# A change to a kernel

A Trainium2 kernel in raw Bass. Each change is traced through the code before it is run; then its result is given, and at the end why.

## The inputs

The reference program's inputs, by name, type and shape:

~~~text
x: float32 [3125, 256]
src: int32 [53125]
dst: int32 [53125]
edge_attr_10: float32 [53125, 10]
edge_attr_4: float32 [53125, 4]
L0_gnn_Wq: float32 [256, 256]
L0_gnn_bq: float32 [256]
L0_gnn_Wk: float32 [256, 256]
L0_gnn_bk: float32 [256]
L0_gnn_Wv: float32 [256, 256]
L0_gnn_bv: float32 [256]
L0_gnn_Ws: float32 [256, 256]
L0_gnn_bs: float32 [256]
L0_mix_Wqkv: float32 [1536, 256]
L0_mix_Wout: float32 [256, 512]
L0_mix_bout: float32 [256]
L0_ffn_gate_w: float32 [256, 8]
L0_ffn_gate_b: float32 [8]
L0_ffn_w1: float32 [8, 256, 1024]
L0_ffn_b1: float32 [8, 1024]
L0_ffn_w2: float32 [8, 1024, 256]
L0_ffn_b2: float32 [8, 256]
L1_gnn_w_00_0: float32 [64, 64]
L1_gnn_w_11_0: float32 [64, 64]
L1_gnn_w_01_1: float32 [64, 64]
L1_gnn_w_10_1: float32 [64, 64]
L1_gnn_fc_w1: float32 [10, 64]
L1_gnn_fc_w2: float32 [64, 1]
L1_mix_Wq: float32 [256, 256]
L1_mix_bq: float32 [256]
L1_mix_Wk: float32 [256, 256]
L1_mix_bk: float32 [256]
L1_mix_Wv: float32 [256, 256]
L1_mix_bv: float32 [256]
L1_mix_Wfc: float32 [256, 256]
L1_mix_bfc: float32 [256]
L1_ffn_W_gat: float32 [256, 16]
L1_ffn_att_src: float32 [4, 4]
L1_ffn_att_dst: float32 [4, 4]
L1_ffn_b_gat: float32 [16]
L1_ffn_ln_gamma: float32 [16]
L1_ffn_ln_beta: float32 [16]
L1_ffn_W1: float32 [4, 256, 512]
L1_ffn_b1: float32 [4, 512]
L1_ffn_W2: float32 [4, 512, 256]
L1_ffn_b2: float32 [4, 256]
L1_ffn_edge_index: int32 [2, 32768]
~~~

## The kernel

This version passes the check below. Parts that the changes do not touch are left out, as marked.

~~~python
import itertools
from contextlib import ExitStack
import concourse.bass as bass
from concourse import mybir
from concourse.bass import ds
F32 = mybir.dt.float32
I32 = mybir.dt.int32
BF = mybir.dt.bfloat16
ALU = mybir.AluOpType
ACT = mybir.ActivationFunctionType
AX = mybir.AxisListType
P = 128
N = 3125
D = 256
NB = (N + P - 1) // P
# ... lines 16 to 21 left out
NONODE = NPAD
E1 = 53125
C1 = (E1 + P - 1) // P
U = 8
T1 = C1 + NB - 1
G1 = (T1 + P - 1) // P
H1 = 8
EG = 32768
CG = EG // P
C2 = (CG + NB + U - 1) // U * U
# ... lines 32 to 44 left out
MH = 16
DH = 64
# ... lines 47 to 74 left out
def wide(ap, shape):
    return ap.to_broadcast(shape)
def make_constants(nc, k):
    with Scope(nc) as s:
        made = s.sem("constants_made")
        with nc.Block(no_gpsimd_drain=True) as block:
            @block.gpsimd
            def _(pool):
# ... lines 83 to 92 left out
                nc.gpsimd.iota(k.head_i[:, :], [[-1, H1]], base=H1, channel_multiplier=1).then_inc(made, 1)
# ... lines 94 to 97 left out
                nc.gpsimd.affine_select(out=k.step_mask[:, :], in_=k.step_mask[:, :], compare_op=ALU.is_gt, fill=0.0,
                                        base=1, pattern=[[-H1, 2 * U]], channel_multiplier=1).then_inc(made, 1)
                nc.gpsimd.affine_select(out=k.head_row[:, :], in_=k.head_row[:, :], compare_op=ALU.not_equal, fill=1.0,
                                        base=0, pattern=[[0, 2 * U], [-1, H1]], channel_multiplier=1).then_inc(made, 1)
                pool.wait_ge(made, 12)
                nc.gpsimd.affine_select(out=k.step_mask[:, :], in_=k.step_mask[:, :], compare_op=ALU.is_gt, fill=0.0,
                                        base=H1, pattern=[[H1, 2 * U]], channel_multiplier=-1).then_inc(made, 1)
# ... lines 105 to 112 left out
            def _(dve):
                v = nc.vector
                dve.wait_ge(made, 16)
                v.tensor_scalar(k.head_i[:, :], k.head_i[:, :], H1 - 1, None, ALU.bitwise_and).then_inc(made, 1)
# ... lines 117 to 123 left out
class Steps:
    def __init__(self, nc, s, k, name, pairs, chunks, groups, e):
        self.nc, self.k, self.pairs, self.chunks, self.groups, self.e = nc, k, pairs, chunks, groups, e
        row = s.sb(name + "last_i", [1, max(chunks, groups * P)], I32)
# ... lines 128 to 273 left out
def segment_softmax(nc, k, name, groups, heads, score, valid, starts, ends, scale, x1, xnT):
    J = groups * heads // 4
    with Scope(nc) as s:
# ... lines 277 to 292 left out
        with nc.Block(no_gpsimd_drain=True) as block:
# ... lines 294 to 326 left out
            def _(act):
# ... lines 328 to 330 left out
                nc.scalar.activation(x[:, :, :, :], x[:, :, :, :], ACT.Exp, scale=scale).then_inc(gone, 1)
# ... lines 332 to 500 left out
def normed_block(nc, k, act, b, slot, sem):
    nc.scalar.activation(slot, k.X[:, ds(b, 1), :].rearrange("p b d -> p (b d)"), ACT.Identity,
                         bias=k.shift[:, ds(b, 1)], scale=k.rstd[:, ds(b, 1)]).then_inc(sem, 1)
AT_COUNT, AT_CUTS, AT_MARK = 1, 5, 11
def project0(nc, k, pj, q_parts, kv_tab, pairs, e):
    PER = 5
    LASTT = NB // B5 - 1
    with Scope(nc) as s:
# ... lines 509 to 512 left out
        kv = s.sb("p0_kv", [P, B5, MH, DH])
# ... lines 514 to 533 left out
        with nc.Block(no_gpsimd_drain=True) as block:
            @block.scalar
            def _(act):
# ... lines 537 to 540 left out
                def turn(i, last=False):
                    for j in range(B5):
# ... lines 543 to 547 left out
                        nc.scalar.activation(kv[:, j, 0:K8, :], ps_m[:, 0:K8, :], ACT.Copy).then_inc(k_kept, 1)
# ... lines 549 to 590 left out
            def _(pe):
# ... lines 592 to 597 left out
                def product(j):
                    for q in range(4):
                        ins = nc.tensor.matmul(dots[:, q, :], kv[:, j, 8 + 2 * q:10 + 2 * q, :].rearrange("p h d -> p (h d)"),
                                               kv[:, j, 2 * q:2 * q + 2, :].rearrange("p h d -> p (h d)"),
# ... lines 602 to 644 left out
            def _(dve):
                v = nc.vector
                v.memset(zero[:, :], 0.0).then_inc(zeroed, 1)
                v.memset(kv[:, B5 - 1], 0.0).then_inc(zeroed, 1)
# ... lines 649 to 664 left out
                def turn(i, first=False, last=False):
                    c = Chain(dve, chain, i * (PER * B5))
                    for j in range(B5):
                        b = i * B5 + j
                        if not first:
# ... lines 670 to 683 left out
                        c.link(v.tensor_tensor(kv[:, j, K8:MH, :], ps_m[:, K8:MH, :], wide(st[:, 2, 0:K8].unsqueeze(2), [P, K8, DH]), ALU.mult))
# ... lines 685 to 705 left out
                turn(0, first=True)
# ... lines 707 to 744 left out
def blocks_of(nc, engine, e, i):
    def loaded(row):
        return nc.values_load_multi_w_load_instructions(
            row, engines=(engine,), min_val=0, max_val=NB - 1,
# ... lines 749 to 753 left out
Q4 = U // 2
B16 = 2 * U
RING = 8
AHEAD = 12
def attention(nc, k, e, q_parts, kv_tab, acc):
    HD = D // H1
    W = D + H1
    SCALE = float(HD ** -0.5)
    halves, duos = T1 // Q4, T1 // 2
    batches = -(-T1 // B16)
    NHOT, NEDGE, NROW = 4, 3, 4
    with Scope(nc) as s:
        kv = s.sb("at_kv", [P, RING * Q4, 2 * D + H1])
        rel_row = s.sb("at_rel_row", [P, NROW, Q4 * P], BF)
        away_n = s.sb("at_away_n", [P, Q4 * P], BF)
        away_e = s.sb("at_away_e", [P, Q4, P])
        hot_n = s.sb("at_hot_n", [P, NHOT, Q4 * P], BF)
        hot_e = s.sb("at_hot_e", [P, NEDGE, Q4, P])
        nothing = s.sb("at_nothing", [P, W], BF)
        first_hot = s.sb("at_first_hot", [P, 2])
        score = s.sb("at_score", [P, 2, B16, H1])
        below = s.sb("at_below", [P, B16, H1])
        flags = s.sb("at_flags", [P, 2, 2, P])
        link = s.sb("at_link", [H1, 2, 2, B16])
        runs = s.sb("at_runs", [P, 2, P])
        corner = s.sb("at_corner", [P, 2, B16])
        ends = s.sb("at_ends", [H1, 2, 36])
        pick = s.sb("at_pick", [P, 2, B16])
        enter = s.sb("at_enter", [P, 2])
        fall = s.sb("at_fall", [H1, 2])
        fade = s.sb("at_fade", [H1, 2])
        fade_diag = s.sb("at_fade_diag", [H1, H1])
        shrink = s.sb("at_shrink", [P, H1])
# ... lines 787 to 790 left out
        corners, entering, fading = ps_t[0:H1, 256:256 + 2 * B16], ps_t[:, 320:356], ps_t[:, 384:384 + H1]
        fwd, bwd = runs[:, 0, :], runs[:, 1, :]
        got = [s.sem(f"at_got{h}") for h in range(RING)]
        rowed = [s.sem(f"at_rowed{h}") for h in range(NROW // 2)]
        flagged = [s.sem(f"at_flagged{h}") for h in range(2)]
        (cleared, away, hotted, built, firsted, asked, multiplied, reduced, scored, turned, chain, cornered, crossed, linked, spread, maxed,
         fell, faded, squared, spanned, rescaled, returned, diffed, exped, weighted, summed, added) = (
            s.sem("at_" + q) for q in (
                "cleared", "away", "hotted", "built", "firsted", "asked", "multiplied", "reduced", "scored", "turned", "chain", "cornered",
                "crossed", "linked", "spread", "maxed", "fell", "faded", "squared", "spanned", "rescaled", "returned", "diffed", "exped",
                "weighted", "summed", "added"))
        weighed = s.sem("at_weighed")
        def slot(hh):
            return slice(hh % RING * Q4, hh % RING * Q4 + Q4)
        def halves_of(j):
            return list(range(4 * j, min(4 * j + 4, halves))) if 0 <= j < batches else []
# ... lines 807 to 823 stand in the diff
                        pool.wait_ge(multiplied, (t - AHEAD) // 2)
# ... lines 825 to 832 stand in the diff
                    if 2 * d >= halves:
                        return
                    if d >= NROW // 2:
                        sp.wait_ge(hotted, 2 * d - NROW + 2)
                    h = d % (NROW // 2)
                    sp.dma_start(rel_row[:, 2 * h:2 * h + 2, :].rearrange("p h n -> p (h n)"),
                                 wide(e.rel_rows[d * U:(d + 1) * U, :].rearrange("t e -> (t e)").rearrange("(a n) -> a n", a=1),
                                      [P, U * P])).then_inc(rowed[h], 16)
                for d in range(2):
                    rows(d)
                for j in range(batches):
                    rows(2 * j + 2)
                    if j >= 2:
                        sp.wait_ge(maxed, j - 1)
                    sp.dma_start(flags[:, j % 2].rearrange("p x e -> p (x e)"),
                                 wide(e.flags_tab[j * B16:(j + 1) * B16].rearrange("t x e -> t (x e)").unsqueeze(1),
                                      [B16, H1, 2 * P])).then_inc(flagged[j % 2], 16)
                    sp.dma_start(link[:, j % 2], wide(e.link_tab[:, j * B16:(j + 1) * B16].unsqueeze(0), [H1, 2, B16]),
                                 allow_slow_non_contiguous=True).then_inc(flagged[j % 2], 16)
                    rows(2 * j + 3)
            @block.scalar
            def _(act):
                a = nc.scalar.activation
                made = [0]
                def node_hot(hh):
                    if hh >= halves:
                        return
                    act.wait_ge(rowed[hh // 2 % (NROW // 2)], 16 * (hh // NROW + 1))
                    if hh:
                        act.wait_ge(hotted, hh)
                    if hh >= NHOT:
                        act.wait_ge(asked, 2 * (hh - NHOT) + 2)
                    a(away_n[:, :], rel_row[:, hh % NROW, :], ACT.Abs, bias=k.neg_col[:, :]).then_inc(away, 1)
                    made[0] += 1
                    act.wait_ge(away, made[0])
                    a(hot_n[:, hh % NHOT, :], away_n[:, :], ACT.Relu, bias=k.ones[:, 0:1], scale=-1.0).then_inc(hotted, 1)
                def first(j):
                    if j >= batches:
# ... lines 871 to 874 left out
                    a(first_hot[:, j % 2:j % 2 + 1], hot_n[:, 4 * j % NHOT, 0:1], ACT.Copy).then_inc(firsted, 1)
                def edge_hot(hh):
                    if hh >= halves:
                        return
                    if hh:
                        act.wait_ge(built, hh)
                    for u in range(Q4):
                        a(away_e[:, u, :], k.count_row[:, 0:P], ACT.Abs, bias=e.rel[:, hh * Q4 + u:hh * Q4 + u + 1], scale=-1.0).then_inc(away, 1)
                    made[0] += Q4
                    act.wait_ge(away, made[0])
# ... lines 885 to 890 stand in the diff
                for x in range(4, 8):
                    node_hot(x)
                for j in range(batches):
                    if j:
                        act.wait_ge(fell, j)
                        a(fade[:, j % 2:j % 2 + 1], fall[:, j % 2:j % 2 + 1], ACT.Exp, scale=SCALE).then_inc(faded, 1)
                    act.wait_ge(diffed, j + 1)
                    for x, hh in enumerate(halves_of(j)):
                        act.wait_ge(got[hh % RING], 16 * Q4 * (hh // RING + 1))
# ... lines 900 to 906 stand in the diff
                    node_hot(4 * j + 10)
                    edge_hot(4 * j + 4)
                    node_hot(4 * j + 11)
            @block.tensor
            def _(pe):
                where = {}
                def fetch(dd):
                    if dd >= duos:
                        return
                    i = dd // Q4
                    if dd % Q4 == 0:
# ... lines 918 to 923 left out
                    for u in range(2):
                        t = 2 * dd + u
                        b = where[i][Q4 * u + dd % Q4]
                        for n in range(3):
                            ins = nc.tensor.matmul(ps_q[dd % 3][:, u, :], hot_n[:, t // Q4 % NHOT, t % Q4 * P:(t % Q4 + 1) * P],
                                                   q_parts[:, ds(b, 1), n, :].rearrange("p a d -> p (a d)"), start=(n == 0), stop=(n == 2))
                    ins.then_inc(asked, 1)
                def attend(j, *xs):
                    for x in xs:
                        p = j * U + x
                        if j < 0 or p >= duos:
                            continue
                        if p >= 2:
                            pe.wait_ge(added, p - 1)
# ... lines 938 to 944 stand in the diff
                            t = 2 * p + u
                            if u == 0:
                                to = ps_a[p % 2][:, 0, 0:W]
                            else:
                                r = nc.s_assert_within(where[p // Q4][U + p % Q4], 0, 1,
                                                       skip_runtime_bounds_check_because="a step's block is its neighbour's or the next one")
                                to = ps_a[p % 2][:, ds(r, 1), 0:W].rearrange("p a w -> p (a w)")
                            nc.tensor.matmul(to, hot_e[:, t // Q4 % NEDGE, t % Q4, :], kv[:, t % (RING * Q4), D:2 * D + H1],
                                             start=(u == 0), stop=(u == 1), skip_group_check=True).then_inc(summed, 1)
                        if p % Q4 == Q4 - 1:
                            del where[p // Q4]
                for x in range(4):
                    fetch(x)
                for j in range(batches + 1):
# ... lines 959 to 970 left out
                    if j < batches:
# ... lines 972 to 974 left out
                    if j < batches:
# ... lines 976 to 985 left out
                        if j:
                            pe.wait_ge(squared, j)
                            nc.tensor.matmul(fading, k.ones[0:H1, :], fade_diag[:, :], start=True, stop=True).then_inc(spanned, 1)
            @block.vector
            def _(dve):
# ... lines 991 to 993 left out
                def load(i):
                    if 0 <= i < T1 // U:
                        base[i] = nc.values_load_multi_w_load_instructions(
                            e.step_row[0:1, i, 0:Q4], engines=(mybir.EngineType.DVE,), min_val=0, max_val=NB - 1,
                            skip_runtime_bounds_check_because="build_steps clamps every block to 0..NB-1")[1]
                def multiply(dd):
                    if dd >= duos:
                        return
                    hh, o = dd // 2, slot(dd // 2).start + dd % 2 * 2
                    dve.wait_ge(got[hh % RING], 16 * Q4 * (hh // RING + 1))
                    dve.wait_ge(asked, dd + 1)
                    rows = kv[:, o:o + 2, 0:D]
                    v.tensor_tensor(rows, rows, ps_q[dd % 3][:, :, :], ALU.mult).then_inc(multiplied, 1)
                def reduce(S, x):
                    if x >= len(S):
                        return
                    hh = S[x]
                    dve.wait_ge(multiplied, 2 * hh + 2)
                    v.tensor_reduce(score[:, hh // 4 % 2, x * Q4:(x + 1) * Q4, :],
                                    kv[:, slot(hh), 0:D].rearrange("p u (h d) -> p u h d", d=HD), AX.X, ALU.add).then_inc(reduced, 1)
                def weight(A, x):
                    if x >= len(A):
                        return
                    hh = A[x]
                    dve.wait_ge(exped, hh + 1)
                    rows = kv[:, slot(hh), D:2 * D].rearrange("p u (h d) -> p u h d", d=HD)
                    v.tensor_tensor(rows, rows, wide(kv[:, slot(hh), 2 * D:2 * D + H1].unsqueeze(3), [P, Q4, H1, HD]),
                                    ALU.mult).then_inc(weighted, 1)
                def add(j, x):
# ... lines 1023 to 1028 left out
                    to = acc[:, ds(base[p // Q4][p % Q4], 2), :]
                    v.tensor_tensor(to, to, ps_a[p % 2][:, :, 0:W], ALU.add).then_inc(added, 1)
                def rescale(j):
                    if j < 1 or j >= batches:
# ... lines 1033 to 1038 left out
                    wide_row = acc[:, ds(b, 1), 0:D].rearrange("p a (h d) -> p (a h) d", d=HD)
                    row = acc[:, ds(b, 1), D:W].rearrange("p a h -> p (a h)")
                    v.scalar_tensor_tensor(out=row, in0=shrink[:, :], scalar=1.0, in1=row, op0=ALU.add, op1=ALU.mult).then_inc(cleared, 1)
                    v.scalar_tensor_tensor(out=wide_row, in0=wide(shrink[:, :].unsqueeze(2), [P, H1, HD]), scalar=1.0, in1=wide_row,
# ... lines 1043 to 1051 left out
                for j in range(batches + 1):
                    S, A, i, at = halves_of(j), halves_of(j - 1), j - 1, U * j
                    last = j == batches
# ... lines 1055 to 1061 left out
                    if 1 <= i < batches:
# ... lines 1063 to 1078 left out
                    if not last and j:
                        v.tensor_copy(ends[:, h, 0:1], ends[:, 1 - h, B16:B16 + 1]).then_inc(cleared, 1)
                    reduce(S, 3)
                    if not last:
                        dve.wait_ge(reduced, S[-1] + 1)
                        v.tensor_tensor(x, x, wide(e.hole[:, j * B16:(j + 1) * B16].unsqueeze(2), [P, B16, H1]), ALU.add).then_inc(scored, 1)
                    add(i, 6)
                    add(i, 7)
                    if not last:
# ... lines 1088 to 1091 left out
                        v.tensor_tensor(corner[:, :, :], wide(runs.rearrange("p a e -> p (a e)")[:, P - 1:P + 1].unsqueeze(2), [P, 2, B16]),
                                        wide(k.step_mask[:, :].unsqueeze(1), [P, 2, B16]), ALU.mult).then_inc(cornered, 1)
                    if not last:
# ... lines 1095 to 1097 left out
                        v.tensor_tensor_scan(ends[:, h, 1:B16 + 1], link[:, h, 0, :], corners[:, 0:B16], ends[:, h, 0:1], ALU.add, ALU.max)
                        c.link(v.tensor_tensor_scan(ends[:, h, B16 + 1:2 * B16 + 1][:, ::-1], link[:, h, 1, ::-1], corners[:, B16:2 * B16][:, ::-1],
# ... lines 1100 to 1103 left out
                        c.link(v.tensor_tensor(pick[:, :, :], entering.rearrange("p (a t) -> p a t", t=18)[:, :, 0:B16],
                                               wide(k.step_mask[:, :].unsqueeze(1), [P, 2, B16]), ALU.mult))
# ... lines 1106 to 1108 left out
                        if j:
                            v.tensor_scalar(fall[:, h:h + 1], ends[:, h, 0:1], ends[:, h, B16 + 1:B16 + 2], 0.0, ALU.subtract,
# ... lines 1111 to 1113 left out
                        v.tensor_tensor(below[:, :, :], x, by_max.rearrange("p (t h) -> p t h", h=H1), ALU.subtract).then_inc(diffed, 1)
                        if j:
                            dve.wait_ge(faded, j)
                            v.scalar_tensor_tensor(out=fade_diag[:, :], in0=wide(fade[:, h:h + 1], [H1, H1]), scalar=-1.0,
                                                   in1=k.ident[0:H1, 0:H1], op0=ALU.add, op1=ALU.mult).then_inc(squared, 1)
                dve.wait_ge(added, duos)
def combine0(nc, k, acc, stats):
    with Scope(nc) as s:
# ... lines 1122 to 1125 left out
        rd = s.sb("c0_rd", [P, NB, H1])
# ... lines 1127 to 1129 left out
        HD = D // H1
        with nc.Block(no_gpsimd_drain=True) as block:
# ... lines 1132 to 1169 left out
            def _(dve):
# ... lines 1171 to 1175 left out
                c.link(v.tensor_scalar(rd[:, :, :], acc[:, 0:NB, D:D + H1], 1e-30, None, ALU.max))
# ... lines 1177 to 1180 left out
                def turn(i, last=False):
                    c = Chain(dve, chain, i * (3 * B5) + 2)
                    for j in range(B5):
                        b = i * B5 + j
                        xb = k.X[:, ds(b, 1), :].rearrange("p a d -> p (a d)")
                        ab = acc[:, ds(b, 1), 0:D].rearrange("p a (g d) -> p (a g) d", d=HD)
                        if not (last and j == B5 - 1):
                            keep(b + 1, (j + 1) % B5)
                        c.link(v.tensor_tensor(ab, ab, wide(rd[:, ds(b, 1), :].rearrange("p a g -> p (a g)").unsqueeze(2), [P, H1, HD]), ALU.mult))
# ... lines 1190 to 1220 left out
def experts0(nc, k, a, x0, buf, out_buf, pairs, pair, place_i):
    FC = FE // P
    TC = [(q * P, min(P, CAP - q * P)) for q in range((CAP + P - 1) // P)]
    w1, w2, b1, got = x0.w1, x0.w2, x0.b1, x0.got
    with Scope(nc) as s:
        b2 = s.sb("x0_b2", [P, 2, D])
        rows = s.sb("x0_rows", [P, 2, len(TC), D])
# ... lines 1228 to 1236 left out
        scatter = Scatter(s, "x0_sc_", SORT_SCATTER, RETURN_SCATTER)
        NL = 4 + len(TC)
        with nc.Block(no_gpsimd_drain=True) as block:
            @block.sync
            def _(sp):
                for i in range(0, NE // 2):
                    for j in range(2):
                        e = i * 2 + j
                        sp.wait_ge(used, e + 1)
                        for c, (o, n) in enumerate(TC):
                            sp.dma_start(rows[0:n, j, c, :], buf[ds(e * CAP + o, n), :]).then_inc(got[j], 16)
# ... lines 1248 to 1262 left out
            def _(pool):
                scatter.run(nc, k, pool, pairs, pair, place_i, pace=pace)
            @block.tensor
            def _(pe):
                pe.sem_inc(used, 2)
                def turn_rows(i, e, j):
                    pe.wait_ge(got[j], i * (16 * NL) + 16 * NL)
                    pe.wait_ge(kept, e + 1)
                    for c in range(KC):
                        for q, (o, n) in enumerate(TC):
                            ins = nc.tensor.transpose(ps_t[c][:, o:o + n], rows[0:n, j, q, c * P:(c + 1) * P], k.ident[0:n, 0:n])
                    ins.then_inc(turned, 1)
                def expert(i, j, last=False):
# ... lines 1276 to 1286 left out
                    for q, (o, n) in enumerate(TC):
# ... lines 1288 to 1301 left out
            def _(act):
                act.sem_inc(h_kept, 2)
                for i in range(0, NE // 2):
                    for j in range(2):
# ... lines 1306 to 1310 left out
                        for q, (o, n) in enumerate(TC):
# ... lines 1312 to 1315 left out
            def _(dve):
# ... lines 1317 to 1323 left out
                def turn(i, first=False, last=False):
                    for j in range(2):
# ... lines 1326 to 1328 left out
                        if not first:
                            dve.wait_ge(out[j], i * (16 * len(TC)))
                        for q, (o, n) in enumerate(TC):
# ... lines 1332 to 1334 left out
                turn(0, first=True)
# ... lines 1336 to 1338 left out
def return0(nc, k, out_buf, slot_i, factor, ef, angular, stats, pairs, pair, place_i, x0):
    with Scope(nc) as s:
# ... lines 1341 to 1348 left out
        scatter = Scatter(s, "re_sc_", RETURN_SCATTER, GRAM_SCATTER)
        with nc.Block(no_gpsimd_drain=True) as block:
# ... lines 1351 to 1365 left out
            def _(pool):
# ... lines 1367 to 1373 left out
                scatter.run(nc, k, pool, pairs, pair, place_i)
                ef.angles(pool, angular)
            @block.vector
            def _(dve):
# ... lines 1378 to 1383 left out
                for g in range(NB // B5):
                    yg, zg = y[:, g * B5:(g + 1) * B5, :], z[:, g * B5:(g + 1) * B5, :]
                    xg = k.X[:, g * B5:(g + 1) * B5, :]
                    S = [P, B5, D]
# ... lines 1388 to 1400 left out
RETURN_SCATTER = C2 // U - 8
GRAM_SCATTER = RETURN_SCATTER + 2
MIX_SCATTER = GRAM_SCATTER + 4
def sort_and_route(nc, k, edge_index, pairs, pair, place_i, buf, slot_i, factor, ef, x0):
    turns = C2 // U
# ... lines 1406 to 1409 left out
    with Scope(nc) as s:
# ... lines 1411 to 1417 left out
        given = work[:, 0:4 * CG].bitcast(I32).rearrange("p (a c) -> p a c", a=2)
        digit_i = work[:, 0:4 * C2].bitcast(I32).rearrange("p (a c) -> p a c", a=2)
        loop = s.sb("so_loop", [P, 2, NB])
        digit = s.sb("so_digit", [P, 2, C2], BF)
        count_h = s.sb("so_count_h", [P, P], BF)
        later = x0.space
        assert later.shape[1] == C2 // U - 2 * LENT
        def lo(i):
            return early[i // LENT][:, i % LENT] if i < 2 * LENT else later[:, i - 2 * LENT]
        hi = s.sb("so_hi", [P, C2, NH], BF)
        upto = s.sb("so_upto", [P, C2, NH])
# ... lines 1429 to 1438 left out
        scatter = Scatter(s, "so_sc_", 0, SORT_SCATTER)
# ... lines 1440 to 1444 left out
        S = [P, NB, NE]
# ... lines 1446 to 1458 left out
        got, iotas, chain, cleared, high, hot, counted, kept, tabled, summed, based = (
            s.sem("so_" + q) for q in ("got", "iotas", "chain", "cleared", "high", "hot", "counted", "kept", "tabled", "summed", "based"))
        turned, lowered, alike, ordered, begun, rounded, split, found, picked, ended, placed = (
            s.sem("so_" + q) for q in ("turned", "lowered", "alike", "ordered", "begun", "rounded", "split", "found", "picked", "ended",
# ... lines 1463 to 1466 left out
        asked, exped, chosen, ranked, routed, zeroed, emptied, ready = (
            s.sem("r0_" + q) for q in ("asked", "exped", "chosen", "ranked", "routed", "zeroed", "emptied", "ready"))
# ... lines 1469 to 1472 left out
        with nc.Block(no_gpsimd_drain=True) as block:
            @block.sync
            def _(sp):
                sp.dma_start(given[:, 0, :], dst_v).then_inc(got, 16)
                sp.dma_start(given[:, 1, :], src_v).then_inc(got, 16)
                sp.wait_ge(zeroed, 1)
                sp.dma_start(buf[0:SLOTS, :].rearrange("s d -> (s d)").rearrange("(p m r) -> p m r", p=P, r=run),
                             wide(sent_rows[:, 0:2, :].rearrange("p x d -> p (x d)")[:, 0:run].unsqueeze(1),
                                  [P, per_part // run, run])).then_inc(emptied, 16)
# ... lines 1482 to 1488 stand in the diff
                ef.load(sp, 0, ef.AHEAD)
                per = KC * FE * 2 // (U * P)
                for load, first in ((x0.load1, 2 * LENT), (x0.load2, 2 * LENT + 2 * per)):
                    for e in range(2):
                        sp.wait_ge(turned, 2 * (first + (e + 1) * per))
                        load(sp, e)
            @block.gpsimd
            def _(pool):
# ... lines 1497 to 1504 left out
                columns = scatter.turns * U
                def upto_turn(i):
                    return i if i <= NB else NB + (i - NB) * (columns - NB) // (turns - NB)
                for i in range(turns):
# ... lines 1509 to 1514 left out
                    for c in range(upto_turn(i), upto_turn(i + 1)):
                        if c >= 2 * U and c % U == 0:
                            pool.wait_ge(scatter.sent[c // U % 2], 16 * U * (c // U // 2))
                        pool.wait_ge(placed, max(c // U + 1, i))
                        scatter.one(nc, pairs, pair, place_i, c // U, c)
                for h in range(2):
                    pool.wait_ge(scatter.sent[h], 16 * U * (scatter.turns // 2))
# ... lines 1522 to 1524 left out
            def _(pe):
# ... lines 1526 to 1541 left out
                for i in range(turns):
                    pe.wait_ge(high, i // HP + 1)
# ... lines 1544 to 1609 left out
            def _(act):
                for i in range(turns):
# ... lines 1612 to 1615 left out
                    if 1 <= i <= NB:
# ... lines 1617 to 1619 left out
                        nc.scalar.activation(xT[:, (i - 1) % 2], ps_t[(i - 1) % 2][:, 0:KC, :], ACT.Copy).then_inc(kept_x, 1)
                    act.wait_ge(counted, i + 1)
                    nc.scalar.activation(upto[:, i * U:(i + 1) * U, :].rearrange("p u n -> p (u n)"), ps_c[i % 2], ACT.Copy).then_inc(kept, 1)
                act.wait_ge(asked, 1)
                nc.scalar.activation(rt[:, 1], rt[:, 0], ACT.Exp).then_inc(exped, 1)
                def row(b):
                    if b >= NB:
                        return
                    if b >= XR:
# ... lines 1629 to 1635 stand in the diff
                    h = i % 2
                    for q in range(2):
                        act.wait_ge(turned, 2 * i + q + 1)
                        if i >= 2:
                            act.wait_ge(sought, 2 * i - 3 + q)
                        nc.scalar.activation(lo_t[:, h, q * (U // 2):(q + 1) * (U // 2), :], ps_t[q][:, :, :], ACT.Copy).then_inc(lowered, 1)
                def round_start(i):
# ... lines 1643 to 1646 left out
                    nc.scalar.activation(part[:, h, :, 0, :], start[:, h], ACT.Copy).then_inc(rounded, 1)
                round_start(0)
                for i in range(turns):
# ... lines 1650 to 1652 left out
                    row(i + 2)
            @block.vector
            def _(dve):
# ... lines 1656 to 1660 left out
                v.tensor_copy(pair[:, 0:CG, 0], given[:, 0, :])
                v.tensor_copy(pair[:, 0:CG, 1], given[:, 1, :])
                v.memset(pair[:, CG:C2, 0], NONODE)
                c.link(v.memset(pair[:, CG:C2, 1], 0))
# ... lines 1665 to 1669 left out
                v.tensor_copy(pair[:, CG:CG + NB, 0], loop[:, 1, :])
                c.link(v.tensor_copy(pair[:, CG:CG + NB, 1], loop[:, 0, :]))
                c.link(v.tensor_scalar(digit_i[:, 0, :], pair[:, :, 0], P - 1, None, ALU.bitwise_and))
                c.link(v.tensor_scalar(digit_i[:, 1, :], pair[:, :, 0], 7, None, ALU.arith_shift_right))
# ... lines 1674 to 1678 left out
                for i in range(turns):
                    if i % HP == 0:
                        v.tensor_tensor(hi[:, i * U:(i + HP) * U, :], wide(count_h[:, 0:NH].unsqueeze(1), [P, HP * U, NH]),
                                        wide(digit[:, 1, i * U:(i + HP) * U].unsqueeze(2), [P, HP * U, NH]), ALU.is_equal).then_inc(high, 1)
# ... lines 1683 to 1692 left out
                dve.wait_ge(exped, 1)
# ... lines 1694 to 1766 left out
                    order(i)
                    if i + 1 < turns:
                        divide(i + 1)
                    if i >= 1:
                        finish(i - 1)
                    if i + 2 < turns:
                        begin(i + 2)
# ... lines 1774 to 1783 stand in the diff
            in_=pair[:, c, :], in_offset=None).then_inc(self.sent[i % 2], 16)
    def run(self, nc, k, pool, pairs, pair, place_i, pace=None):
# ... lines 1786 to 1799 stand in the diff
    LOADS = C1 * P // LD
    AHEAD = 4
    def __init__(self, nc, s, a, attr, emb, e, scale):
        Q, W2, T = self.Q, self.W2, self.TILES
        assert C1 * P % self.LD == 0 and T * 32 == P and 10 * W2 <= 32
        self.nc, self.a, self.e, self.scale, self.emb_loads = nc, a, e, scale, emb
        self.emb_space = s.sb("ef_emb", [P, 2, 2 * Q])
        self.emb = self.emb_space[:, :, :].rearrange("p a (b q) -> p (a b) q", q=Q)
# ... lines 1808 to 1830 left out
    def load(self, sp, first, last):
        for x in range(first, last):
# ... lines 1833 to 1862 left out
    def activate(self, act, ps_h, ps_r, hs):
        T = self.TILES
        SILU_NORM = 1.679177
        def take(x):
# ... lines 1867 to 1869 left out
            self.nc.scalar.activation(self.rad[:, x % 2, :], ps_r[x % 2][:, :], ACT.Copy,
                                      scale=float(SILU_NORM / 8.0 * self.scale)).then_inc(self.taken, 1)
        for x in range(self.LOADS):
            if x >= 2:
                act.wait_ge(self.radial, x - 1)
            for t in range(T):
                n = T * x + t
                act.wait_ge(self.hid, n + 1)
                self.nc.scalar.activation(hs[x % 2][:, t, :], ps_h[n % self.HB][:, :], ACT.Silu, scale=float(10.0 ** -0.5)).then_inc(self.acted, 1)
# ... lines 1879 to 1887 left out
def gram1(nc, k, x_tab, sums, e, ef, angular, factor, acc, pairs, pair, place_i):
    with Scope(nc) as s:
# ... lines 1890 to 1895 left out
        rows = s.sb("ef_rows", [P, G1, 4, P])
# ... lines 1897 to 1901 left out
        scatter = Scatter(s, "g1_sc_", GRAM_SCATTER, MIX_SCATTER)
        with nc.Block(no_gpsimd_drain=True) as block:
# ... lines 1904 to 1911 left out
            def _(pool):
# ... lines 1913 to 1916 left out
                scatter.run(nc, k, pool, pairs, pair, place_i)
# ... lines 1918 to 1926 left out
            def _(pe):
# ... lines 1928 to 1931 left out
                for i in range(0, NB // B5):
# ... lines 1933 to 1938 left out
                    if i < G1:
                        pe.wait_ge(made, i + 1)
                        for m in range(4):
                            ins = nc.tensor.transpose(bank[i][:, m, :], rows[:, i, m, :], k.ident[:, :])
# ... lines 1943 to 1950 left out
            def _(dve):
# ... lines 1952 to 1962 left out
                def make(g):
                    dve.wait_ge(by_step, 16 * G1)
                    v.tensor_tensor(rows[:, g], angular[:, g].rearrange("p e m -> p m e"),
# ... lines 1966 to 1986 left out
def mixer_matrix1(nc, k, sums, G, g_bias, pairs, pair, place_i):
    HD = 32
    with Scope(nc) as s:
# ... lines 1990 to 1997 left out
        scatter = Scatter(s, "m1x_sc_", MIX_SCATTER, C2 // U)
        wkT, wvT, wfcT = k.fcT
        bk, bv, bfc = (k.bias1[:, j * D:(j + 1) * D] for j in range(3))
        with nc.Block(no_gpsimd_drain=True) as block:
            @block.gpsimd
            def _(pool):
                scatter.run(nc, k, pool, pairs, pair, place_i)
# ... lines 2005 to 2034 left out
            def _(dve):
# ... lines 2036 to 2039 left out
                for h in range(P // HD):
                    v.memset(mask[h * HD:(h + 1) * HD, h * HD:(h + 1) * HD], 1.0 / N)
# ... lines 2042 to 2057 left out
def convolve(nc, k, e, x_tab, factor, acc):
    turns = T1 // U
    M = 64
    RT = 4
    with Scope(nc) as s:
# ... lines 2063 to 2069 left out
        counted = held[:, T1 + U:T1 + U + P // 4, :].rearrange("p t m -> p (t m)")
# ... lines 2071 to 2074 left out
        with nc.Block(no_gpsimd_drain=True) as block:
# ... lines 2076 to 2097 left out
            def _(act):
                for i in range(turns):
                    h = i % 2
                    act.wait_ge(got[i % RT], 16 * U * (i // RT + 1))
                    for u in range(U):
# ... lines 2103 to 2106 left out
                        for m in range(3):
                            ins = nc.scalar.activation(msg[:, h, u, D + m * M:D + (m + 1) * M], xg[:, i % RT, u, 0:M], ACT.Copy,
                                                       scale=factor[:, t:t + 1, 1 + m])
                        ins.then_inc(scaled, 1)
            @block.vector
            def _(dve):
                v = nc.vector
                S = [P, U, 3, M]
# ... lines 2115 to 2133 left out
                def add(i, blocks):
                    for u, b in enumerate(blocks):
                        t = i * U + u
                        dve.wait_ge(summed, t + 1)
                        for n in range(2):
                            if t:
                                dve.wait_ge(added, 2 * t + n - 1)
                            row = acc[:, ds(b, 1), n * D:(n + 1) * D].rearrange("p a w -> p (a w)")
                            v.tensor_tensor(row, row, ps[u % R][:, n * D:(n + 1) * D], ALU.add).then_inc(added, 1)
                v.tensor_copy(held[:, 0:T1, :], factor[:, 0:T1, :]).then_inc(kept, 1)
# ... lines 2144 to 2149 left out
                dve.wait_ge(added, 2 * T1)
# ... lines 2151 to 2432 left out
def gate_scores(nc, k, e, h_tab, d_parts, rows, score, x1, xnT, y_tab):
    turns = T2 // U
    RT = 4
    with Scope(nc) as s:
# ... lines 2437 to 2449 left out
        row = [s.sem(f"gs_row{h}") for h in range(2)]
# ... lines 2451 to 2453 left out
        with nc.Block(no_gpsimd_drain=True) as block:
# ... lines 2455 to 2489 left out
            def _(pe):
                pe.wait_ge(x1.got, x1.loads)
                def spread_row(i):
                    if i >= turns:
                        return
                    pe.wait_ge(row[i % 2], 16 * (i // 2 + 1))
# ... lines 2496 to 2517 left out
            def _(dve):
# ... lines 2519 to 2526 left out
                def add(i):
# ... lines 2528 to 2535 left out
                    v.tensor_copy(rows[:, i * U:(i + 1) * U, :], hg[:, g, :, 0:16]).then_inc(freed, 1)
# ... lines 2537 to 2560 left out
def gate_sums(nc, k, e, rows, weight, acc, x1, xnT):
    W = 16 + H2
    W3 = 64
    turns = T2 // U
# ... lines 2565 to 2572 left out
    with Scope(nc) as s:
# ... lines 2574 to 2582 left out
        with nc.Block(no_gpsimd_drain=True) as block:
# ... lines 2584 to 2607 left out
            def _(act):
                def slice_off(c, n):
# ... lines 2610 to 2613 left out
                    nc.scalar.activation(part[:, c % 2, :, n, 16:W], weight[:, c * CS:(c + 1) * CS, :], ACT.Copy).then_inc(cut, 1)
# ... lines 2615 to 2623 left out
            def _(dve):
# ... lines 2625 to 2627 left out
                def weigh(c):
                    at = slice(c * CS, (c + 1) * CS)
                    r = rows[:, at, :].rearrange("p t (g d) -> p t g d", d=NX)
                    v.tensor_tensor(r, r, wide(weight[:, at, :].unsqueeze(3), [P, CS, H2, NX]), ALU.mult).then_inc(left, 1)
# ... lines 2632 to 2670 left out
def top_two(nc, k, acc, row_cols, gates, y, back, y_tab):
    with Scope(nc) as s:
# ... lines 2673 to 2677 left out
        with nc.Block(no_gpsimd_drain=True) as block:
# ... lines 2679 to 2689 left out
            def _(dve):
                v = nc.vector
                c = Chain(dve, chain)
                row = lambda j: wide(row_cols[:, 16 * j:16 * j + 16].unsqueeze(1), S16)
# ... lines 2694 to 2730 left out
def experts1(nc, k, x1, y, back, y_tab, gates, out):
# ... lines 2732 to 2735 left out
    with Scope(nc) as s:
# ... lines 2737 to 2741 left out
        with nc.Block(no_gpsimd_drain=True) as block:
            @block.sync
            def _(sp):
                for x, b in enumerate(order):
# ... lines 2746 to 2748 left out
                    if b + RING1 < EARLY:
                        slot = b % RING1
                        sp.dma_start(y[:, slot].rearrange("p e d -> p (e d)"), y_tab[(b + RING1) * P:(b + RING1 + 1) * P, :]).then_inc(back[slot], 16)
# ... lines 2752 to 2845 left out
def program(nc, a, out):
    with Scope(nc) as s:
# ... lines 2848 to 2857 left out
        with Scope(nc) as g:
# ... lines 2859 to 2877 left out
            with Scope(nc) as side:
                angular = side.sb("ef_angular", [P, G1, P, 4])
                pair = side.sb("gating_pair", [P, C2, 2], I32)
# ... lines 2881 to 2911 left out
            with Scope(nc) as t:
                acc = t.sb("acc2", [P, NB, 16 + H2])
                with Scope(nc) as t2:
                    rows = t2.sb("gate_edge_rows", [P, G2 * P, 16])
# ... lines 2916 to 2932 left out
def kernel(**inputs):
# ... lines 2934 to 2938 left out
    pairs = np.full(((C1 + 1) * P, 2), NONODE, dst.dtype)
    pairs[:, 1] = 0
    pairs[0, 0] = -1
# ... lines 2942 to 2960 left out
~~~

## The check

Each version is built for the chip and then run in the instruction-level simulator with its race detector on. The run must end, and the outputs must be finite and agree with the reference within bounds. A version can fail by a data race, a semaphore race, a deadlock, NaN or inf, wrong values, a read of memory that it has not written, or a refusal by the build. The simulator fills memory that was never written with NaN and refuses most reads of bytes that still belong to an earlier tile.

## Change 1, to the kernel above

~~~diff
--- before.py
+++ after.py
@@ -807,17 +807,7 @@
         with nc.Block(no_gpsimd_drain=True) as block:
             @block.gpsimd
             def _(pool):
-                def weigh(j):
-                    hh = 4 * j + 2
-                    if hh >= halves:
-                        return
-                    pool.wait_ge(exped, hh + 1)
-                    rows = kv[:, slot(hh), D:2 * D].rearrange("p u (h d) -> p u h d", d=HD)
-                    nc.gpsimd.tensor_tensor(rows, rows, wide(kv[:, slot(hh), 2 * D:2 * D + H1].unsqueeze(3), [P, Q4, H1, HD]),
-                                            ALU.mult).then_inc(weighed, 1)
                 for t in range(T1):
-                    if t >= RING * Q4 and t % B16 == 1:
-                        weigh((t - RING * Q4) // B16)
                     if t >= RING * Q4:
                         pool.wait_ge(summed, t - RING * Q4 + 1)
                     if t >= AHEAD + 2:
@@ -825,8 +815,6 @@
                     nc.gpsimd.indirect_dma_start(
                         out=kv[:, t % (RING * Q4), 0:2 * D], out_offset=None, in_=kv_tab,
                         in_offset=bass.IndirectOffsetOnAxis(ap=e.src[:, t:t + 1], axis=0)).then_inc(got[t // Q4 % RING], 16)
-                for j in range((T1 - 2 - RING * Q4) // B16 + 1, batches):
-                    weigh(j)
             @block.sync
             def _(sp):
                 def rows(d):
@@ -885,6 +873,16 @@
                     if hh >= NEDGE:
                         act.wait_ge(summed, (hh - NEDGE + 1) * Q4)
                     a(hot_e[:, hh % NEDGE], away_e[:, :, :], ACT.Relu, bias=k.ones[:, 0:1], scale=-1.0).then_inc(built, 1)
+                def weigh(j, us):
+                    hh = 4 * j + 2
+                    if hh >= halves:
+                        return
+                    act.wait_ge(exped, hh + 1)
+                    for u in us:
+                        for h in range(H1):
+                            row = kv[:, hh % RING * Q4 + u, D + h * HD:D + (h + 1) * HD]
+                            ins = a(row, row, ACT.Copy, scale=kv[:, hh % RING * Q4 + u, 2 * D + h:2 * D + h + 1])
+                        ins.then_inc(weighed, 1)
                 for x in range(4):
                     node_hot(x)
                 edge_hot(0)
@@ -900,7 +898,9 @@
                         a(kv[:, slot(hh), 2 * D:W + D], below[:, x * Q4:(x + 1) * Q4, :], ACT.Exp, scale=SCALE).then_inc(exped, 1)
                     first(j + 1)
                     edge_hot(4 * j + 1)
+                    weigh(j, (0, 1))
                     node_hot(4 * j + 8)
+                    weigh(j, (2, 3))
                     edge_hot(4 * j + 2)
                     node_hot(4 * j + 9)
                     edge_hot(4 * j + 3)
@@ -938,7 +938,7 @@
                         nc.tensor.matmul(ps_a[p % 2][:, 1, 0:W], nothing[:, 0:P], nothing[:, :], start=True, stop=False, skip_group_check=True)
                         pe.wait_ge(built, p // 2 + 1)
                         if p // 2 % 4 == 2:
-                            pe.wait_ge(weighed, p // 8 + 1)
+                            pe.wait_ge(weighed, Q4 * (p // 8 + 1))
                         else:
                             pe.wait_ge(weighted, p // 8 * 3 + (0, 1, 0, 2)[p // 2 % 4] + 1)
                         for u in range(2):
@@ -1482,7 +1482,10 @@
                 sp.wait_ge(iotas, 2)
                 sp.dma_start(pairs[0:1, :], edge[0:1, 0, 0, :]).then_inc(ended, 16)
                 sp.dma_start(pairs[C2 * P + 1:(C2 + 1) * P, :].rearrange("(a r) b -> a r b", a=1), edge[:, 1, 0:P - 1, :]).then_inc(ended, 16)
-                sp.wait_ge(ended, 32)
+                sp.wait_ge(high, 1)
+                sp.dma_start(pairs[Scatter.FILLED * P + 1:C2 * P + 1, :].rearrange("(c p) b -> p c b", p=P),
+                             pair[:, Scatter.FILLED:C2, :]).then_inc(ended, 16)
+                sp.wait_ge(ended, 48)
                 sp.wait_ge(emptied, 16)
                 ef.weights(sp)
                 sp.wait_ge(turned, 4 * LENT)
@@ -1629,7 +1632,7 @@
                         act.wait_ge(gone[b % XR], 16 * (b // XR))
                     normed_block(nc, k, act, b, sent_rows[:, b % XR, :], ready)
                 act.wait_ge(emptied, 16)
-                act.wait_ge(ended, 32)
+                act.wait_ge(ended, 48)
                 row(0)
                 row(1)
                 def lower(i):
@@ -1774,10 +1777,13 @@
                 finish(turns - 1)
                 dve.wait_ge(placed, turns)
 class Scatter:
+    FILLED = CG + NB
     def __init__(self, s, name, first, last):
         self.first, self.turns = first, last - first
         assert self.turns % 2 == 0
         self.sent = [s.sem(name + f"sent{h}") for h in range(2)]
+    def columns(self, i):
+        return range((self.first + i) * U, min((self.first + i + 1) * U, self.FILLED))
     def one(self, nc, pairs, pair, place_i, i, c):
         nc.gpsimd.indirect_dma_start(
             out=pairs, out_offset=bass.IndirectOffsetOnAxis(ap=place_i[:, c:c + 1], axis=0),
@@ -1786,14 +1792,13 @@
         for i in range(self.turns):
             if i >= 2:
                 pool.wait_ge(self.sent[i % 2], 16 * U * (i // 2))
-            for u in range(U):
-                c = (self.first + i) * U + u
+            for u, c in enumerate(self.columns(i)):
                 if pace is not None:
                     for sem, count in pace(i * U + u):
                         pool.wait_ge(sem, count)
                 self.one(nc, pairs, pair, place_i, i, c)
         for h in range(2):
-            pool.wait_ge(self.sent[h], 16 * U * (self.turns // 2))
+            pool.wait_ge(self.sent[h], 16 * sum(len(self.columns(i)) for i in range(h, self.turns, 2)))
 class EdgeRadial:
     Q, W2, TILES, HB = 512, 2, 4, 6
     LD = Q * W2 * TILES
~~~

### Trace

1. The diff, in order.
   - Attention, pool: `weigh` and its two call sites are removed, so the pool only gathers into `kv`.
   - Attention, scalar: a new `weigh(j, us)` scales `kv[:, hh % RING * Q4 + u, D:2D]` by head, incrementing `weighed` once per `u`. It is called as (0,1) after `edge_hot(4j+1)` and as (2,3) after `node_hot(4j+8)`.
   - Attention, tensor: the `weighed` target becomes `Q4 * (p // 8 + 1)`.
   - Sort, sync: a new DMA copies `pair[:, 281:288, :]` to `pairs` rows 35969..36864. It is gated by `high` ≥ 1, and `ended` rises to 48.
   - Sort, scalar: its `ended` wait becomes 48.
   - `Scatter`: `FILLED`, `columns`, and shorter loops and final counts.

2. Constants. NB = 25, C1 = 416, T1 = 440, halves = 110, duos = 220, batches = 28. CG = 256, C2 = 288, FILLED = 281, and there are 36 scatter turns. H1 = 8 and HD = 32.

3. Coverage of the new `weigh`. For j = 0, hh = 2, slots 8..11. For j = 13, hh = 54, 54 % 8 = 6, slots 24..27. For j = 26, hh = 106, slots 8..11. For j = 27, hh = 110, which returns. Columns are `D + h*HD` to `D + (h+1)*HD`, so h = 0 gives 256..287 and h = 7 gives 480..511. That matches the old `(h d)` view. The scale is column `2*D + h`, 512..519, inside a row of 520. The arithmetic is unchanged.

4. Who writes the scale and the value rows? The exponent instruction writes `2*D:W + D`, which is 512..519, and increments `exped`. `act.wait_ge(exped, hh + 1)` asks for 4j+3. All four exponents of batch j are already issued on this queue, so the wait covers x = 2 and is met without another engine. The value rows come from the gather, and the same loop has `act.wait_ge(got[hh % RING], 16 * Q4 * (hh // RING + 1))` before each exponent. For hh = 54 that is 64*7 = 448, the complete count for that use of ring slot 6. Both reads are ordered.

5. Operand legality. `kv` is fp32 SBUF, the row is [128, 32] and the scale is [128, 1]. The Trainium skill's ScalarE page allows a `[128,1]` per-partition pointer as scale and SBUF operands. Copy is among the cheap functions in every set. `convolve` has the same form, Copy with an AP scale. Nothing here invites a refusal.

6. Counts on `weighed`. Eight activations per `u`, the last one incrementing: two from the first call, two from the second, four per batch. Does one increment cover the seven unsignalled writes before it? The skill's PSUM page calls the ScalarE queue strict FIFO, and the increment rides on the eighth engine instruction. `convolve` signals the three activations of its `for m in range(3)` loop with one increment in the same manner. At p = 4 the tensor engine waits for 4; at p = 108, p//2 = 54, 54 % 4 = 2, it waits for 4*14 = 56; at p = 212, 4*27 = 108. The total produced is 27*4 = 108. Exact.

7. Could the tensor engine wait for weights that the scalar queue cannot reach? At p = 8j+4 it first has `pe.wait_ge(built, p // 2 + 1)` = 4j+3. That count comes from `edge_hot(4j+2)`, which is queued after both `weigh` calls. The tensor engine therefore already depended on that later point of the scalar queue, `node_hot(4j+8)` included. `weigh` itself waits only for its own engine's past work, so no cycle is added.

8. Refill of a ring slot. The gather at step t waits for `summed` ≥ t-31, so the tensor engine has read the slot, after the `weighed` wait that follows the in-place writes. Are the DVE's reads in `reduce` for hh = 4j+2 still ordered before refill? `weighed` follows `exped`, which follows `act.wait_ge(diffed, j + 1)`; `diffed` comes after `reduced` was waited for. The chain holds without the pool. The DVE's `weight` calls lie partly in left-out lines, but the `weighted` target of 3 per batch with half 2 excluded is unaltered.

9. What went with the pool blocks? Only waits on `exped`. The gather writes columns 0..511, not the 512..519 that exponents write, and its own `summed` and `multiplied` waits remain. Pool work only shrinks.

10. `Scatter` counts. Turns below 35 have columns entirely under 281, up to 34*8+7 = 279. The mixer run has first = 34, turns = 2: i = 0 gives 272..279, i = 1 gives only 280. The final waits are 16*8 = 128 and 16*1 = 16, the exact sums. Its `i >= 2` wait never runs. The 28..30 and 30..34 runs keep full counts of 16*8 per turn. The sort block's local `columns` does not collide with the method.

11. Is the source of the new DMA written? The DVE memsets `pair[:, CG:C2, 0]` to NONODE and column 1 to 0, then the loop copies cover 256..280. Digits are then computed from the whole `pair` under `Chain` links, and the `hi` comparison increments `high`. So `high` ≥ 1 follows every printed write of `pair`, and later DVE work prints no write to it.

12. Shapes and destination. 36865 - 35969 = 896 = 7*128 rows; the view [128, 7, 2] matches the source, with a contiguous last dim. Row 0 and rows 36865..36991 belong to the two other DMAs, so those three are disjoint. The partition is dim 0 on the SBUF side.

13. Do the scatters fill exactly the other rows? Columns 0..280 hold 35968 entries, rows 1..35968 after the offset of one. The seven omitted columns all carry key NONODE, the largest. A column-ordered stable rank would place their 896 entries last, at 35968..36863. The deciding rank lines are left out. Any loop padding lies in earlier columns and ranks before them.

14. Could a scatter to `pairs` overlap the new DMA unordered? The first scatter waits for `placed`, which needs the lookup fed by `lowered`. The scalar queue produces `lowered` only after `act.wait_ge(ended, 48)`. Three DMAs at 16 make 48, so all three have landed. Later scatters follow on the same pool program, and sync also waits for 48 before proceeding.

15. A hang through `high`? The DVE raises it before `dve.wait_ge(exped, 1)`, from input DMAs issued at the head of the sync queue. The zero fill that raises `emptied` was issued before this wait, so sync holds back nothing that the DVE's first `high` prints as needed.

16. Weighing. No printed line gives a failure. The riskiest new access is the direct write of the padding rows, closed against scatters by the `ended` ≥ 48 wait ahead of `lowered`; the remaining doubt is the unseen tie order in the ranking. The in-place scaling is closed by `exped`, `got` and the exact `weighed` target. The forecast is a pass.

Verdict before the run: it passes the check (chance of passing: 88 in 100).

### Result

The version passed the check. It also gave the right result on a Trainium2 chip.

## Why change 1 passed

A near version failed with a semaphore race:

~~~text
SemaphoreRace: Activation (I-29483) waits for semaphore $138 so_ended >= 32, which can be met by SP (I-26800) (incremented it to 16), SP (I-26801) (incremented it to 32) and also by SP (I-26801) (incremented it to 32), SP (I-26803) (incremented it to 48): on hardware the wait may pass after either.
~~~

From that version to this one:

~~~diff
--- before.py
+++ after.py
@@ -1633,5 +1633,5 @@
                     normed_block(nc, k, act, b, sent_rows[:, b % XR, :], ready)
                 act.wait_ge(emptied, 16)
-                act.wait_ge(ended, 32)
+                act.wait_ge(ended, 48)
                 row(0)
                 row(1)
~~~

The change adds a third DMA on `ended`, issued by sync after `sp.wait_ge(high, 1)`. Three increments of 16 make 48, and the DMAs finish independently, so only the full total says that any particular one has landed. The place most easily broken is the scalar queue's wait on that semaphore. With `act.wait_ge(ended, 48)` the wait needs all three, and sync's own `sp.wait_ge(ended, 48)` matches.

The near version differs only in keeping `act.wait_ge(ended, 32)`. Its message says that the Activation wait for `so_ended` >= 32 can be met by SP (I-26800) with SP (I-26801), or by SP (I-26801) with SP (I-26803), which takes the count to 48. So 32 could be reached with one of the first two DMAs still in flight. The rule, a threshold that different increments can meet, comes from the message; the Trainium skill's DMA page says the same of two DMAs in flight on one semaphore.

In the kernel before the change, 32 was the full total of the two DMAs, so the same line was sound there.

The moved scaling holds because `weighed` rises by Q4 = 4 per batch in order on one engine, and the target became `Q4 * (p // 8 + 1)`.

The trace in hindsight. The forecast was right. Step 14 decides it: "Three DMAs at 16 make 48, so all three have landed" is the exact count that the near version lacked. It uses the count to order the scatters and does not spell out that 32 would be ambiguous. Step 6's totals recount: 27 batches of 4 give 108, with targets 4, 56 and 108. Step 10's 128 and 16 and step 12's 896 rows also recount. Step 13 rested on the left-out ranking lines and step 14 on the left-out lookup between `lowered` and `placed`; step 8 left part of the `weight` calls unseen. The pass, in the simulator and on the chip, settles step 13's doubt about where the padding entries rank, for the inputs run.

To carry over. When a change adds a DMA to a semaphore that others already use, check that every wait on it, on every engine, asks for the new full total, unless the new DMA is ordered after that wait or after the DMAs that the wait counts; otherwise a wait left at the old total can be met by a different set of DMAs.
